# A change to a kernel

A Trainium2 kernel in raw Bass for eight cores. Each change is traced through the code before it is run; then its result is given, and at the end why.

## The inputs

From the reference program:

~~~python
kernel_name = 'mk_seq_preln_d1_jaxref_1024_8058e7'
def setup_inputs(seed: int = 0):
    np.random.seed(seed)
    _w = jnp.asarray
    def _L0_attn_setup():
        import jax, jax.numpy as jnp
        import numpy as np
        import math
        HIDDEN = 1024
        HEADS = 16
        HEAD_DIM = HIDDEN // HEADS
        NUM_FEATURES = 64
        B, N = (4, 4096)
        def _feature_map(x, rf):
            proj = jnp.einsum('bhnd,fd->bhnf', x, rf) / jnp.sqrt(jnp.float32(NUM_FEATURES))
            norm = jnp.linalg.norm(x, axis=-1, keepdims=True)
            return jnp.exp(proj - norm)
        key = jax.random.key(seed)
        ks = jax.random.split(key, 5)
        x = jax.random.normal(ks[0], (B, N, HIDDEN), dtype=jnp.float32)
        w_qkv = jax.random.normal(ks[1], (3 * HIDDEN, HIDDEN), dtype=jnp.float32) / math.sqrt(HIDDEN)
        w_out = jax.random.normal(ks[2], (HIDDEN, HIDDEN), dtype=jnp.float32) / math.sqrt(HIDDEN)
        b_out = jnp.zeros((HIDDEN,), dtype=jnp.float32)
        random_features = jax.random.normal(ks[3], (NUM_FEATURES, HEAD_DIM), dtype=jnp.float32)
        return {'x': x, 'w_qkv': w_qkv, 'w_out': w_out, 'b_out': b_out, 'random_features': random_features}
    _L0_attn_in = _L0_attn_setup()
    def _L0_ffn_setup():
        import jax, jax.numpy as jnp
        import numpy as np
        HIDDEN = 1024
        INTER = 4096
        key = jax.random.key(seed)
        k1, k2, k3, k4, k5 = jax.random.split(key, 5)
        hidden_states = jax.random.normal(k1, (4, 2048, HIDDEN), dtype=jnp.float32)
        W1 = jax.random.normal(k2, (HIDDEN, INTER), dtype=jnp.float32) * (1.0 / np.sqrt(HIDDEN))
        b1 = jax.random.normal(k3, (INTER,), dtype=jnp.float32) * 0.02
        W2 = jax.random.normal(k4, (INTER, HIDDEN), dtype=jnp.float32) * (1.0 / np.sqrt(INTER))
        b2 = jax.random.normal(k5, (HIDDEN,), dtype=jnp.float32) * 0.02
        return {'hidden_states': hidden_states, 'W1': W1, 'b1': b1, 'W2': W2, 'b2': b2}
    _L0_ffn_in = _L0_ffn_setup()
    _d = {
        "L0_attn_x": _L0_attn_in["x"],
        "L0_attn_w_qkv": _L0_attn_in["w_qkv"],
        "L0_attn_w_out": _L0_attn_in["w_out"],
        "L0_attn_b_out": _L0_attn_in["b_out"],
        "L0_attn_random_features": _L0_attn_in["random_features"],
        "L0_ffn_W1": _L0_ffn_in["W1"],
        "L0_ffn_b1": _L0_ffn_in["b1"],
        "L0_ffn_W2": _L0_ffn_in["W2"],
        "L0_ffn_b2": _L0_ffn_in["b2"],
    }
    _x0 = _d["L0_attn_x"]
    _d["L0_attn_x"] = jax.random.normal(jax.random.fold_in(jax.random.key(seed), 1), (8, 2048, 1024), dtype=_x0.dtype)
    del _x0
    return _d
~~~

## The kernel

This version passes the check below.

~~~python
import math
import numpy as np
from contextlib import ExitStack
import concourse.bass as bass
import concourse.mybir as mybir
from concourse.bass_utils import run_bass_kernel_spmd
F32 = mybir.dt.float32
BF16 = mybir.dt.bfloat16
AF = mybir.ActivationFunctionType
OP = mybir.AluOpType
NCORES = 8
D = 1024
T = 2048
INTER = 4096
NT = T // 128
NC = 4
def build_nc():
    nc = bass.Bass("TRN2", target_bir_lowering=False)
    x_h = nc.dram_tensor("x", [T, D], F32, kind="ExternalInput").ap()
    wq_h = nc.dram_tensor("wq", [2 * 128, 4096], F32, kind="ExternalInput").ap()
    wk_h = nc.dram_tensor("wk", [8 * 128, 1024], F32, kind="ExternalInput").ap()
    wv_h = nc.dram_tensor("wv", [2 * 128, 4096], F32, kind="ExternalInput").ap()
    wo_h = nc.dram_tensor("wo", [2 * 128, 4096], F32, kind="ExternalInput").ap()
    w1_h = nc.dram_tensor("w1", [8 * 128, 4096], F32, kind="ExternalInput").ap()
    w2_h = nc.dram_tensor("w2", [8 * 128, 4096], F32, kind="ExternalInput").ap()
    id_h = nc.dram_tensor("ident", [128, 128], F32, kind="ExternalInput").ap()
    rf2_h = nc.dram_tensor("rf2", [128, 128], F32, kind="ExternalInput").ap()
    obk_h = nc.dram_tensor("obk", [128, 128], F32, kind="ExternalInput").ap()
    nqw_h = nc.dram_tensor("nqw", [128, 64], F32, kind="ExternalInput").ap()
    exp_h = nc.dram_tensor("expf", [128, 1024], F32, kind="ExternalInput").ap()
    bout_h = nc.dram_tensor("bout", [128, 1024], F32, kind="ExternalInput").ap()
    b1_h = nc.dram_tensor("b1", [128, 32], F32, kind="ExternalInput").ap()
    b2_h = nc.dram_tensor("b2", [128, 1024], F32, kind="ExternalInput").ap()
    out_h = nc.dram_tensor("out", [T, D], F32, kind="ExternalOutput").ap()
    es = ExitStack()
    with es:
        def sbuf(n, sh, dt, stack=es):
            return stack.enter_context(nc.sbuf_tensor(n, sh, dt))
        def sem(n):
            return es.enter_context(nc.semaphore(n))
        xr = sbuf("xr", [128, NT * 1024], F32)
        uT = sbuf("uT", [128, NC * 4096], BF16)
        cst = sbuf("cst", [128, 4], F32)
        b1s = sbuf("b1_sb", [128, 32], F32)
        bias = sbuf("bias_rows", [128, 1024], F32)
        ident = sbuf("ident_bf", [128, 128], BF16)
        rf2b = sbuf("rf2_bf", [128, 128], BF16)
        obkb = sbuf("obk_bf", [128, 128], BF16)
        onec = sbuf("onec_bf", [128, 8], BF16)
        nqwb = sbuf("nqw_bf", [128, 64], BF16)
        expfb = sbuf("expf_bf", [128, 1024], BF16)
        ssb = sbuf("s_sb", [128, 8], F32)
        bnst = [sbuf(f"bnst{i}", [128, 12], F32) for i in range(2)]
        mv = sbuf("mv", [128, 2 * 32], F32)
        lnv = sbuf("lnv", [128, 32], F32)
        rstd = sbuf("rstd", [128, 32], F32)
        nkl = sbuf("nkl", [128, 64], F32)
        nk = [sbuf(f"nk{i}", [128, 64], F32) for i in range(NC)]
        ub = [sbuf(f"ub{i}", [128, 1024], BF16) for i in range(2)]
        esq = ExitStack()
        kb2 = sbuf("k2", [128, 4096], BF16, esq)
        kqa = sbuf("ksq_a", [128, 4096], BF16, esq)
        esq.close()
        wqb = sbuf("wq_bf", [128, 8192], BF16)
        esw = ExitStack()
        kb0 = sbuf("k0", [128, 4096], BF16, esw)
        kb1 = sbuf("k1", [128, 4096], BF16, esw)
        esw.close()
        wob = sbuf("wo_bf", [128, 8192], BF16)
        esx = ExitStack()
        wkb = sbuf("wk_bf", [128, 8192], BF16, esx)
        wvb = sbuf("wv_bf", [128, 8192], BF16, esx)
        esx.close()
        esx = ExitStack()
        qp = [sbuf(f"qp{i}", [128, 4096], BF16, esx) for i in range(2)]
        kvb = sbuf("KV_bf", [128, 1024], BF16, esx)
        scols = sbuf("s_cols", [128, 256], BF16, esx)
        rE = sbuf("rE", [128, 512], F32, esx)
        rL = sbuf("rL", [128, 512], F32, esx)
        rRb = sbuf("rRb", [128, 512], BF16, esx)
        ubx = [sbuf(f"ubx{i}", [128, 1024], BF16, esx) for i in range(2)]
        esx.close()
        w2c = [sbuf(f"w2_c{i}", [128, 4096], BF16) for i in range(2)]
        h_odd = sbuf("h_odd", [128, 8192], BF16)
        esy = ExitStack()
        kb3 = sbuf("k3", [128, 4096], BF16, esy)
        kqb = sbuf("ksq_b", [128, 4096], BF16, esy)
        esy.close()
        w2a = [sbuf(f"w2_a{i}", [128, 4096], BF16) for i in range(2)]
        esz = ExitStack()
        kpre = [sbuf(f"kpre{i}", [128, 1024], F32, esz) for i in range(2)]
        kp = [sbuf(f"kp{i}", [128, 1024], BF16, esz) for i in range(2)]
        vb = [sbuf(f"v{i}", [128, 1024], BF16, esz) for i in range(2)]
        esz.close()
        w1a = [sbuf(f"w1_a{i}", [128, 4096], BF16) for i in range(2)]
        ub2 = ub + ubx
        kb, kq = [kb0, kb1, kb2, kb3], [kqa, kqb]
        q_c, sqq = kb3, kqb
        h = [wqb, h_odd]
        W1s = [w1a, [wob[:, 0:4096], wob[:, 4096:8192]]]
        W2s = [w2a, w2c]
        esp = ExitStack()
        Tb = [esp.enter_context(nc.psum_tensor(f"T{i}", [128, 1024], BF16)) for i in range(8)]
        esp.close()
        PP = [es.enter_context(nc.psum_tensor(f"P{i}", [128, 1024], F32)) for i in range(4)]
        def bank(i):
            return PP[i // 2][:, (i % 2) * 512:(i % 2 + 1) * 512]
        TBK = [2 + n % 2 for n in range(16)]
        m_x = [sem(f"x_in{g}") for g in range(NT)]
        m_id, m_rf, m_ob, m_nw, m_ex, m_b1, m_bo, m_b2 = [
            sem(n + "_in") for n in ("ident", "rf", "obk", "nqw", "expf", "b1", "bout", "b2")]
        m_wk = [sem(f"wk_in{i}") for i in range(8)]
        m_wv = [sem(f"wv_in{i}") for i in range(2)]
        m_wq = [sem(f"wq_in{i}") for i in range(2)]
        m_wo = [sem(f"wo_in{i}") for i in range(2)]
        m_w1 = [sem(f"w1_in{i}") for i in range(8)]
        m_w2 = [sem(f"w2_in{i}") for i in range(8)]
        m_tr = [sem(f"tr_in{c}") for c in range(NC)]
        m_out = sem("out_done")
        p_t, p_k, p_nk, p_v, p_p, p_kv, p_ks = [
            sem("pe_" + n) for n in ("tr", "k", "nk", "v", "projk", "kv", "ksum")]
        p_q, p_pj, p_nq, p_den, p_rb, p_m, p_wo, p_h, p_o = [
            sem("pe_" + n) for n in ("q", "projq", "nq", "den", "rb", "m", "wo", "h", "o")]
        a_lnv, a_rs, a_ut, a_k, a_nkl, a_nk, a_kp, a_v, a_kvb, a_q, a_qp, a_rl, a_re, a_rE, a_rn, a_rr, a_m, a_h = [
            sem("act_" + n) for n in ("lnv", "rstd", "uT", "k", "nkl", "nk", "kp", "v", "kvb", "q", "qp", "rl",
                                      "re", "rE", "rn", "rr", "m", "h")]
        a_warm = sem("act_table")
        d_id = sem("dve_ident")
        d_wz = sem("dve_warm")
        d_init, d_bn, d_mv, d_u, d_sk, d_kpre, d_ss, d_kz, d_kvb, d_sc, d_sq, d_rD, d_qs, d_m, d_x, d_o = [
            sem("dve_" + n) for n in ("init", "bn", "mv", "u", "sqk", "kpre", "ksum", "kvzero", "kvb", "scols",
                                      "sqq", "rD", "qs", "m", "x", "o")]
        d_b1, d_b2 = sem("dve_bout"), sem("dve_b2")
        N_INIT = 4
        def kn(c, j, half=0):
            return c * 8 + j + 1 + (0 if c < 1 else 8 if c > 1 else 8 * half)
        def xt(g):
            return xr[:, g * 1024:(g + 1) * 1024]
        def sp_prog(s):
            def xload(g):
                s.dma_start(out=xt(g), in_=x_h[g * 128:(g + 1) * 128, :]).then_inc(m_x[g], 16)
            for g in range(4):
                xload(g)
            for g in range(4, 6):
                xload(g)
            s.wait_ge(m_wk[2], 16)
            for g in range(6, 8):
                xload(g)
            s.wait_ge(m_wk[6], 16)
            for g in range(8, 16):
                xload(g)
            s.wait_ge(d_id, 1)
            s.dma_start(out=bias[:], in_=bout_h).then_inc(m_bo, 16)
            s.dma_start(out=b1s[:], in_=b1_h).then_inc(m_b1, 16)
            s.wait_ge(d_b1, 16)
            s.dma_start(out=bias[:], in_=b2_h).then_inc(m_b2, 16)
            for g in range(NT):
                c = g // 4
                if g % 4 == 0:
                    s.wait_ge(p_q, c * 8 + 8)
                s.wait_ge(d_u, 16 + g + 1)
                s.dma_start(out=uT[:, c * 4096:(c + 1) * 4096].rearrange("p (d t) -> p d t", d=8)
                            [:, :, (g % 4) * 128:(g % 4 + 1) * 128], in_=ub2[g % 4][:],
                            transpose=True).then_inc(m_tr[c], 16)
            for n in range(15):
                s.wait_ge(d_o, 48 + n + 1)
                s.dma_start(out=out_h[n * 128:(n + 1) * 128, :], in_=xt(n)).then_inc(m_out, 16)
            for r in range(2):
                s.wait_ge(d_o, 64 + r)
                s.dma_start(out=out_h[15 * 128:16 * 128, r * 512:(r + 1) * 512],
                            in_=xr[:, 15 * 1024 + r * 512:15 * 1024 + (r + 1) * 512]).then_inc(m_out, 16)
            s.wait_ge(m_out, 17 * 16)
        def pool_prog(g):
            def load(out, in_, s):
                g.dma_start(out=out, in_=in_).then_inc(s, 16)
            g.wait_ge(m_x[0], 16)
            for j in range(8):
                load(wkb[:, j * 1024:(j + 1) * 1024], wk_h[j * 128:(j + 1) * 128, :], m_wk[j])
            load(obkb[:], obk_h, m_ob)
            load(rf2b[:], rf2_h, m_rf)
            g.wait_ge(m_x[13], 16)
            for i in range(2):
                load(wvb[:, i * 4096:(i + 1) * 4096], wv_h[i * 128:(i + 1) * 128, :], m_wv[i])
            load(expfb[:], exp_h, m_ex)
            load(nqwb[:], nqw_h, m_nw)
            g.wait_ge(p_nk, 3)
            load(wqb[:, 4096:8192], wq_h[128:256, :], m_wq[1])
            g.wait_ge(p_p, 8)
            for i in range(2):
                load(wob[:, i * 4096:(i + 1) * 4096], wo_h[i * 128:(i + 1) * 128, :], m_wo[i])
            g.wait_ge(p_p, 12)
            load(wqb[:, 0:4096], wq_h[0:128, :], m_wq[0])
            def w1(i, dst):
                load(dst, w1_h[i * 128:(i + 1) * 128, :], m_w1[i])
            def w2(i, dst):
                load(dst, w2_h[i * 128:(i + 1) * 128, :], m_w2[i])
            g.wait_ge(p_ks, 16)
            for i in range(2):
                w1(i, W1s[0][i][:])
            g.wait_ge(p_pj, 32)
            g.wait_ge(p_nq, 4)
            for i in range(2):
                w2(i, W2s[0][i][:])
            g.wait_ge(p_wo, 16)
            g.wait_ge(m_tr[3], 64)
            for i in range(2):
                w1(2 + i, W1s[1][i])
                w2(2 + i, W2s[1][i][:])
            for gp in range(2, 4):
                g.wait_ge(p_h, (gp - 1) * 16)
                for i in range(2):
                    w1(2 * gp + i, W1s[gp % 2][i][:] if gp % 2 == 0 else W1s[1][i])
                g.wait_ge(p_o, (gp - 1) * 16)
                for i in range(2):
                    w2(2 * gp + i, W2s[gp % 2][i][:])
        def pe_prog(t):
            free = {}
            def take(*banks):
                for b in banks:
                    for s, v in free.get(b, ()):
                        t.wait_ge(s, v)
            def tr(n):
                b = TBK[n]
                take(b)
                t.wait_ge(d_u, n + 1)
                for dc in range(8):
                    ins = t.transpose(Tb[b][:, dc * 128:(dc + 1) * 128], ub[n % 2][:, dc * 128:(dc + 1) * 128],
                                      ident[:])
                ins.then_inc(p_t, 1)
                free[b] = [(a_ut, n + 1)]
            def busy(count):
                for _ in range(count):
                    t.matmul(bank(7), kb3[:, 0:128], kb3[:, 0:512], start=True, stop=True)
            def kgroup(c, j, half=0):
                b = j % 2
                lo, w = (half * 256, 256) if c == 1 else (0, 512)
                take(b)
                if c == 0:
                    t.wait_ge(m_wk[j], 16)
                if j == 0 and c == 1:
                    t.wait_ge(a_ut, 6 + 2 * half)
                elif j == 0:
                    t.wait_ge(a_ut, 4 * c + 4)
                for dc in range(8):
                    at = c * 4096 + dc * 512 + lo
                    ins = t.matmul(bank(b)[:, 0:w], wkb[:, (j * 8 + dc) * 128:(j * 8 + dc + 1) * 128],
                                   uT[:, at:at + w], start=dc == 0, stop=dc == 7)
                ins.then_inc(p_k, 1)
                free[b] = [(a_k, kn(c, j, half))]
            def nkprod(c, b):
                take(b)
                if c == 0:
                    t.wait_ge(m_ob, 16)
                t.wait_ge(d_sk, kn(c, 7, 1))
                for s4 in range(4):
                    for j in range(8):
                        ins = t.matmul(bank(b)[:, s4 * 16:(s4 + 1) * 16],
                                       kq[c % 2][:, j * 512 + s4 * 128:j * 512 + (s4 + 1) * 128],
                                       obkb[:, 16 * j:16 * (j + 1)], start=j == 0, stop=j == 7)
                ins.then_inc(p_nk, 1)
                free[b] = [(a_nkl, c + 1)]
            def vprod(g):
                c, s4 = g // 4, g % 4
                for r in range(2):
                    b = 4 + r
                    take(b)
                    for dc in range(8):
                        if g == 0 and r == 0 and dc % 4 == 0:
                            t.wait_ge(m_wv[dc // 4], 16)
                        ins = t.matmul(bank(b), uT[:, c * 4096 + dc * 512 + s4 * 128:
                                                   c * 4096 + dc * 512 + (s4 + 1) * 128],
                                       wvb[:, dc * 1024 + r * 512:dc * 1024 + (r + 1) * 512],
                                       start=dc == 0, stop=dc == 7)
                    ins.then_inc(p_v, 1)
                    free[b] = [(a_v, 2 * g + r + 1)]
            def projk(g):
                c, s4 = g // 4, g % 4
                take(2, 3)
                if g == 0:
                    t.wait_ge(m_rf, 16)
                t.wait_ge(a_k, kn(c, 7, 1))
                for p in range(8):
                    ins = t.matmul(PP[1][:, p * 128:(p + 1) * 128],
                                   kb[c][:, p * 512 + s4 * 128:p * 512 + (s4 + 1) * 128], rf2b[:],
                                   start=True, stop=True)
                ins.then_inc(p_p, 1)
                free[2] = free[3] = [(d_kpre, g + 1)]
            def kvks(g, b):
                t.wait_ge(a_kp, g + 1)
                t.wait_ge(a_v, 2 * g + 2)
                for p in range(8):
                    ins = t.matmul(PP[3][:, p * 128:(p + 1) * 128], vb[g % 2][:, p * 128:(p + 1) * 128],
                                   kp[g % 2][:, p * 128:(p + 1) * 128],
                                   start=g == 0 and p % 4 == 0, stop=g == NT - 1, skip_group_check=True)
                ins.then_inc(p_kv, 1)
                take(b)
                for p in range(8):
                    ins = t.matmul(bank(b)[:, p:p + 1], kp[g % 2][:, p * 128:(p + 1) * 128], onec[:, 0:1],
                                   start=True, stop=True)
                ins.then_inc(p_ks, 1)
                free[b] = [(d_ss, g + 1)]
            def kstage(c):
                if c == 1:
                    for j in range(8):
                        kgroup(1, j, 0)
                        if j in (2, 5):
                            tr(6 + j // 5)
                    nkprod(0, 4)
                    for j in range(8):
                        kgroup(1, j, 1)
                        if j in (1, 2, 4, 5):
                            tr(8 + (1, 2, 4, 5).index(j))
                    return
                for j in range(8):
                    kgroup(c, j)
                    if c >= 2 and j == 1:
                        nkprod(c - 1, 4)
                    if c == 0 and j in (3, 5):
                        tr(4 + j // 5)
                    elif c == 2 and j % 2 == 0:
                        tr(12 + j // 2)
            def sstage(c):
                for s4 in range(4):
                    g = 4 * c + s4
                    vprod(g)
                    if g == 0:
                        nkprod(3, 0)
                    projk(g)
                    if g > 0:
                        kvks(g - 1, 1)
            def projq(c, p):
                b = 2 + p % 2
                take(b)
                t.wait_ge(a_q, c * 8 + p + 1)
                t.matmul(bank(b), rf2b[:], q_c[:, p * 512:(p + 1) * 512], start=True, stop=True).then_inc(p_pj, 1)
                free[b] = [(a_qp, c * 8 + p + 1)]
            def nqprod(c):
                take(2)
                if c == 0:
                    t.wait_ge(m_nw, 16)
                t.wait_ge(d_sq, c * 8 + 8)
                for a in range(2):
                    for i in range(4):
                        p = 2 * i + a
                        ins = t.matmul(bank(2)[32 * i:32 * (i + 1), :], nqwb[:, 32 * a:32 * (a + 1)],
                                       sqq[:, p * 512:(p + 1) * 512], start=a == 0, stop=a == 1,
                                       tile_position=(0, 32 * i))
                ins.then_inc(p_nq, 1)
                free[2] = [(a_rl, c + 1)]
            def den(c):
                take(3)
                t.wait_ge(a_qp, c * 8 + 8)
                if c == 0:
                    t.wait_ge(d_sc, 4)
                for a in range(2):
                    for i in range(4):
                        p = 2 * i + a
                        ins = t.matmul(bank(3)[32 * i:32 * (i + 1), :], scols[:, 32 * p:32 * (p + 1)],
                                       qp[c % 2][:, p * 512:(p + 1) * 512], start=a == 0, stop=a == 1,
                                       tile_position=(0, 32 * i))
                ins.then_inc(p_den, 1)
                free[3] = [(d_rD, c + 1)]
            def rb(c, p):
                b = 4 + p % 2
                take(b)
                if p == 0:
                    if c == 0:
                        t.wait_ge(m_ex, 16)
                    t.wait_ge(a_rr, c + 1)
                t.matmul(bank(b), expfb[:, p * 128:(p + 1) * 128], rRb[:], start=True, stop=True).then_inc(p_rb, 1)
                free[b] = [(d_qs, c * 8 + p + 1)]
            def mprod(p):
                take(6, 7)
                if p == 0:
                    t.wait_ge(a_kvb, 1)
                    t.wait_ge(d_kvb, 1)
                if p % 4 == 0:
                    t.wait_ge(m_wo[p // 4], 16)
                for r in range(2):
                    ins = t.matmul(bank(6 + r), kvb[:, p * 128:(p + 1) * 128],
                                   wob[:, p * 1024 + r * 512:p * 1024 + (r + 1) * 512], start=True, stop=True)
                ins.then_inc(p_m, 1)
                free[6] = free[7] = [(a_m, p + 1), (d_m, p + 1)]
            def wo(g, lo):
                c, s4 = g // 4, g % 4
                take(lo, lo + 1)
                if s4 == 0:
                    t.wait_ge(d_qs, c * 8 + 8)
                    if c == 0:
                        t.wait_ge(a_m, 8)
                        t.wait_ge(d_m, 8)
                for p in range(8):
                    for r in range(2):
                        ins = t.matmul(bank(lo + r), qp[c % 2][:, p * 512 + s4 * 128:p * 512 + (s4 + 1) * 128],
                                       wob[:, p * 1024 + r * 512:p * 1024 + (r + 1) * 512], start=p == 0, stop=p == 7)
                ins.then_inc(p_wo, 1)
                free[lo] = free[lo + 1] = [(d_x, g + 1)]
            def qstage(c):
                for j in range(8):
                    b = j % 2
                    take(b)
                    if c == 0 and j % 4 == 0:
                        t.wait_ge(m_wq[j // 4], 16)
                    for dc in range(8):
                        ins = t.matmul(bank(b), wqb[:, (j * 8 + dc) * 128:(j * 8 + dc + 1) * 128],
                                       uT[:, c * 4096 + dc * 512:c * 4096 + (dc + 1) * 512],
                                       start=dc == 0, stop=dc == 7)
                    ins.then_inc(p_q, 1)
                    free[b] = [(a_q, c * 8 + j + 1)]
                    if j > 0:
                        projq(c, j - 1)
                    if c == 0:
                        if j == 0:
                            kvks(NT - 1, 4)
                            free[6] = free[7] = [(a_kvb, 1), (d_kvb, 1)]
                        if j >= 3:
                            mprod(j - 3)
                    elif c == 1:
                        if j == 0:
                            den(0)
                        if j < 3:
                            mprod(5 + j)
                        if j >= 4:
                            rb(0, 2 * (j - 4))
                            rb(0, 2 * (j - 4) + 1)
                    else:
                        if 3 <= j <= 6:
                            rb(c - 1, 2 * (j - 3))
                            rb(c - 1, 2 * (j - 3) + 1)
                if c < 2:
                    projq(c, 7)
                    nqprod(c)
            def wostage(c):
                for s4 in range(4):
                    wo(4 * c + s4, 4 + 2 * (s4 % 2))
                    if s4 == 0 and c > 0:
                        projq(c + 1, 7)
                        nqprod(c + 1)
                    if s4 == 1:
                        den(c + 1)
            def ffn1(gp, th, ic):
                lo = 2 * ((ic + 1) % 2)
                take(lo, lo + 1)
                if ic % 4 == 0:
                    t.wait_ge(m_w1[2 * gp + ic // 4], 16)
                    if gp == 0 and ic == 0:
                        for c in range(2 * th, 2 * th + 2):
                            t.wait_ge(m_tr[c], 64)
                w = W1s[gp % 2][ic // 4]
                for dc in range(8):
                    for r in range(2):
                        ch = 2 * th + r
                        ins = t.matmul(bank(lo + r), w[:, (ic % 4) * 1024 + dc * 128:(ic % 4) * 1024 + (dc + 1) * 128],
                                       uT[:, ch * 4096 + dc * 512:ch * 4096 + (dc + 1) * 512],
                                       start=dc == 0, stop=dc == 7)
                ins.then_inc(p_h, 1)
                free[lo] = free[lo + 1] = [(a_h, (gp * 2 + th) * 8 + ic + 1)]
            def ffn2(gp, th, s8):
                blk = 2 * gp + th
                lo = 6 if s8 % 2 == 0 else 4
                last = gp == 3 and th == 1 and s8 == 7
                if s8 == 0:
                    for i in range(2):
                        t.wait_ge(m_w2[2 * gp + i], 16)
                    t.wait_ge(a_h, blk * 8 + 7)
                order = [(r, i) for r in range(2) for i in range(8)] if last else \
                        [(r, i) for i in range(8) for r in range(2)]
                take(lo, lo + 1)
                for r, i in order:
                    if s8 == 0 and i == 7:
                        t.wait_ge(a_h, blk * 8 + 8)
                    ins = t.matmul(bank(lo + r), h[blk % 2][:, i * 1024 + s8 * 128:i * 1024 + (s8 + 1) * 128],
                                   W2s[gp % 2][i // 4][:, (i % 4) * 1024 + r * 512:(i % 4) * 1024 + (r + 1) * 512],
                                   start=i == 0, stop=i == 7)
                    if last and i == 7:
                        ins.then_inc(p_o, 1)
                if not last:
                    ins.then_inc(p_o, 1)
                free[lo] = free[lo + 1] = [(d_o, blk * 8 + s8 + 1)]
            t.wait_ge(d_wz, 1)
            busy(30)
            t.wait_ge(d_id, 1)
            for n in range(4):
                tr(n)
                busy((8, 8, 5, 5)[n])
            t.wait_ge(d_init, N_INIT)
            for c in range(NC):
                kstage(c)
            for c in range(NC):
                sstage(c)
            qstage(0)
            for c in range(1, NC):
                qstage(c)
                wostage(c - 1)
            for ic in range(8):
                ffn1(0, 0, ic)
                if ic < 4:
                    rb(3, 2 * ic)
                    rb(3, 2 * ic + 1)
                else:
                    wo(12 + ic - 4, 4)
            for s8 in range(8):
                ffn2(0, 0, s8)
            for blk in range(1, 8):
                for ic in range(8):
                    ffn1(blk // 2, blk % 2, ic)
                for s8 in range(8):
                    ffn2(blk // 2, blk % 2, s8)
        def act_prog(s):
            def ln(n):
                s.wait_ge(d_mv, n + 1)
                s.activation(out=lnv[:, n:n + 1], in_=mv[:, 2 * n + 1:2 * n + 2], func=AF.Ln,
                             bias=cst[:, 0:1]).then_inc(a_lnv, 1)
                s.wait_ge(a_lnv, n + 1)
                s.activation(out=rstd[:, n:n + 1], in_=lnv[:, n:n + 1], func=AF.Exp, scale=-0.5).then_inc(a_rs, 1)
            def ut(n):
                c, s4 = n // 4, n % 4
                s.wait_ge(p_t, n + 1)
                s.copy(out=uT[:, c * 4096:(c + 1) * 4096].rearrange("p (d t) -> p d t", d=8)[:, :, s4 * 128:
                                                                                              (s4 + 1) * 128],
                       in_=Tb[TBK[n]].ap().rearrange("p (d t) -> p d t", d=8)).then_inc(a_ut, 1)
            def kcopy(c, j, half=0):
                lo, w = (half * 256, 256) if c == 1 else (0, 512)
                s.wait_ge(p_k, kn(c, j, half))
                s.copy(out=kb[c][:, j * 512 + lo:j * 512 + lo + w], in_=bank(j % 2)[:, 0:w]).then_inc(a_k, 1)
            def nkrows(c):
                s.wait_ge(p_nk, c + 1)
                if c > 0:
                    s.wait_ge(a_nk, c)
                s.activation(out=nkl[:], in_=bank(4 if c < 3 else 0)[:, 0:64], func=AF.Ln).then_inc(a_nkl, 1)
                s.wait_ge(a_nkl, c + 1)
                s.activation(out=nk[c][:], in_=nkl[:], func=AF.Exp, scale=0.5).then_inc(a_nk, 1)
            def kstage(c):
                if c == 0:
                    for j in range(8):
                        kcopy(0, j)
                        if j in (2, 4, 6):
                            ln(3 + j // 2)
                        if j in (3, 5):
                            ut(4 + j // 5)
                elif c == 1:
                    for j in range(8):
                        kcopy(1, j, 0)
                        if j in (0, 4):
                            ln(7 + j // 4)
                        if j in (2, 5):
                            ut(6 + j // 5)
                    nkrows(0)
                    ln(9)
                    for j in range(8):
                        kcopy(1, j, 1)
                        if j in (1, 2, 4, 5):
                            ut(8 + (1, 2, 4, 5).index(j))
                        if j in (1, 3, 6):
                            ln(10 + (1, 3, 6).index(j))
                else:
                    for j in range(8):
                        if c == 2 and j == 0:
                            ln(13)
                        kcopy(c, j)
                        if j == 1:
                            nkrows(c - 1)
                        if c == 2 and j in (2, 4):
                            ln(13 + j // 2)
                        if c == 2 and j % 2 == 0:
                            ut(12 + j // 2)
            def sstage(c):
                for s4 in range(4):
                    g = 4 * c + s4
                    for r in range(2):
                        s.wait_ge(p_v, 2 * g + r + 1)
                        if g >= 2:
                            s.wait_ge(p_kv, g - 1)
                        s.copy(out=vb[g % 2][:, r * 512:(r + 1) * 512], in_=bank(4 + r)).then_inc(a_v, 1)
                    if g == 0:
                        nkrows(3)
                    s.wait_ge(d_kpre, g + 1)
                    if g >= 2:
                        s.wait_ge(p_ks, g - 1)
                    s.activation(out=kp[g % 2][:], in_=kpre[g % 2][:], func=AF.Exp).then_inc(a_kp, 1)
            def qcopy(c, j):
                s.wait_ge(p_q, c * 8 + j + 1)
                s.copy(out=q_c[:, j * 512:(j + 1) * 512], in_=bank(j % 2)).then_inc(a_q, 1)
            def qexp(c, p):
                s.wait_ge(p_pj, c * 8 + p + 1)
                s.activation(out=qp[c % 2][:, p * 512:(p + 1) * 512], in_=bank(2 + p % 2), func=AF.Exp,
                             scale=0.125).then_inc(a_qp, 1)
            def mcopy(p):
                s.wait_ge(p_m, p + 1)
                s.copy(out=wob[:, p * 1024:p * 1024 + 512], in_=bank(6)).then_inc(a_m, 1)
            def rows(c):
                s.wait_ge(p_nq, c + 1)
                if c > 0:
                    s.wait_ge(a_rn, c)
                s.activation(out=rE[:], in_=bank(2), func=AF.Ln).then_inc(a_rl, 1)
                s.wait_ge(a_rl, c + 1)
                s.activation(out=rL[:], in_=rE[:], func=AF.Exp, scale=0.5).then_inc(a_re, 1)
                s.wait_ge(a_re, c + 1)
                s.activation(out=rE[:], in_=rL[:], func=AF.Exp, bias=cst[:, 1:2]).then_inc(a_rE, 1)
            def recip(c):
                s.wait_ge(d_rD, c + 1)
                s.activation(out=rL[:], in_=rE[:], func=AF.Ln).then_inc(a_rn, 1)
                s.wait_ge(a_rn, c + 1)
                if c > 0:
                    s.wait_ge(p_rb, 8 * c)
                s.activation(out=rRb[:], in_=rL[:], func=AF.Exp, scale=-1.0).then_inc(a_rr, 1)
            def qstage(c):
                for j in range(8):
                    qcopy(c, j)
                    if c == 0 and j == 0:
                        s.wait_ge(p_kv, NT)
                        s.wait_ge(d_kz, 2)
                        s.copy(out=kvb[0:64, :].rearrange("p (a f) -> p a f", a=8)[:, :, 0:64],
                               in_=PP[3][0:64, :].rearrange("p (a f) -> p a f", a=8)[:, :, 0:64]).then_inc(a_kvb, 1)
                    if c == 1 and j == 0:
                        rows(0)
                    if c >= 2 and j == 0:
                        ln(16 + 4 * (c - 2) + 3)
                    if j > 0:
                        qexp(c, j - 1)
                    if c == 0 and j >= 3:
                        mcopy(j - 3)
                    if c == 1 and j < 3:
                        mcopy(5 + j)
                    if c == 1 and j == 1:
                        recip(0)
                if c < 2:
                    qexp(c, 7)
            def wostage(c):
                n0 = 16 + 4 * c
                if c > 0:
                    qexp(c + 1, 7)
                rows(c + 1)
                ln(n0)
                ln(n0 + 1)
                recip(c + 1)
                ln(n0 + 2)
            def hidden(gp, th, ic):
                blk = 2 * gp + th
                s.wait_ge(p_h, blk * 8 + ic + 1)
                if blk >= 2 and ic == 0:
                    s.wait_ge(p_o, (blk - 1) * 8)
                i = 8 * gp + ic
                s.activation(out=h[blk % 2][:, ic * 1024:(ic + 1) * 1024], in_=PP[(ic + 1) % 2][:], func=AF.Relu,
                             bias=b1s[:, i:i + 1]).then_inc(a_h, 1)
            s.dma_start(out=bias[:, 0:128], in_=id_h).then_inc(m_id, 16)
            s.wait_ge(d_init, N_INIT)
            s.activation(out=lnv[:, 31:32], in_=cst[:, 0:1], func=AF.Ln).then_inc(a_warm, 1)
            ln(0)
            ln(1)
            ut(0)
            ln(2)
            ut(1)
            ln(3)
            ut(2)
            ut(3)
            for c in range(NC):
                kstage(c)
            for c in range(NC):
                sstage(c)
            qstage(0)
            for c in range(1, NC):
                qstage(c)
                wostage(c - 1)
            s.wait_ge(m_b1, 16)
            hidden(0, 0, 0)
            ln(27)
            hidden(0, 0, 1)
            hidden(0, 0, 2)
            hidden(0, 0, 3)
            hidden(0, 0, 4)
            ln(28)
            hidden(0, 0, 5)
            ln(29)
            hidden(0, 0, 6)
            hidden(0, 0, 7)
            ln(30)
            s.wait_ge(a_warm, 1)
            ln(31)
            for blk in range(1, 8):
                for ic in range(8):
                    hidden(blk // 2, blk % 2, ic)
        def dve_prog(v):
            def stats(n):
                x = xt(n % 16)
                if n < 16:
                    v.wait_ge(m_x[n], 16)
                else:
                    v.wait_ge(d_x, n - 16 + 1)
                if n >= 2:
                    v.wait_ge(d_mv, n - 1)
                for r in range(2):
                    v.bn_stats(bnst[n % 2][:, 6 * r:6 * (r + 1)], x[:, r * 512:(r + 1) * 512]).then_inc(d_bn, 1)
                v.wait_ge(d_bn, 2 * n + 2)
                v.bn_aggr(mv[:, 2 * n:2 * n + 2], bnst[n % 2].ap().rearrange("p (a b) -> p a b", a=2)
                          ).then_inc(d_mv, 1)
            def norm(n):
                v.wait_ge(a_rs, n + 1)
                if n >= 20:
                    if n % 4 == 0:
                        v.wait_ge(m_tr[(n - 20) // 4], 64)
                elif 2 <= n < 18:
                    v.wait_ge(p_t, n - 1)
                u = ub[n % 2] if n < 16 else ub2[n % 4]
                v.tensor_scalar(out=u[:], in0=xt(n % 16), scalar1=mv[:, 2 * n:2 * n + 1],
                                scalar2=rstd[:, n:n + 1], op0=OP.subtract, op1=OP.mult).then_inc(d_u, 1)
            def sqk(c, j, half=0):
                lo, w = (half * 256, 256) if c == 1 else (0, 512)
                v.wait_ge(a_k, kn(c, j, half))
                src = kb[c][:, j * 512 + lo:j * 512 + lo + w]
                v.tensor_mul(kq[c % 2][:, j * 512 + lo:j * 512 + lo + w], src, src).then_inc(d_sk, 1)
            def ksum(g, b):
                v.wait_ge(p_ks, g + 1)
                if g > 0:
                    v.wait_ge(d_ss, g)
                v.tensor_add(ssb[:], ssb[:], bank(b)[:, 0:8]).then_inc(d_ss, 1)
            def kstage(c):
                if c == 0:
                    stats(4)
                    sqk(0, 0)
                    norm(4)
                    stats(5)
                    sqk(0, 1)
                    norm(5)
                    sqk(0, 2)
                    stats(6)
                    sqk(0, 3)
                    norm(6)
                    sqk(0, 4)
                    stats(7)
                    sqk(0, 5)
                    norm(7)
                    sqk(0, 6)
                    sqk(0, 7)
                elif c == 1:
                    stats(8)
                    sqk(1, 0)
                    norm(8)
                    sqk(1, 1)
                    stats(9)
                    sqk(1, 2)
                    norm(9)
                    sqk(1, 3)
                    stats(10)
                    for j in range(4, 8):
                        sqk(1, j)
                    norm(10)
                    stats(11)
                    sqk(1, 0, 1)
                    sqk(1, 1, 1)
                    norm(11)
                    for j in range(2, 5):
                        sqk(1, j, 1)
                    stats(12)
                    sqk(1, 5, 1)
                    norm(12)
                    sqk(1, 6, 1)
                    sqk(1, 7, 1)
                else:
                    for j in range(8):
                        if c == 2 and j in (0, 2, 4):
                            stats(13 + j // 2)
                        sqk(c, j)
                        if c == 2 and j in (0, 2, 4):
                            norm(13 + j // 2)
            def sstage(c):
                for s4 in range(4):
                    g = 4 * c + s4
                    v.wait_ge(p_p, g + 1)
                    v.wait_ge(a_nk, c + 1)
                    if g >= 2:
                        v.wait_ge(a_kp, g - 1)
                    v.scalar_tensor_tensor(
                        out=kpre[g % 2].ap().rearrange("p (a f) -> p a f", a=16),
                        in0=PP[1].ap().rearrange("p (a f) -> p a f", a=16), scalar=0.125,
                        in1=nk[c][:, s4 * 16:(s4 + 1) * 16][:, :, None].broadcast_to([128, 16, 64]),
                        op0=OP.mult, op1=OP.subtract).then_inc(d_kpre, 1)
                    if g > 0:
                        ksum(g - 1, 1)
                    if g == 0:
                        v.wait_ge(m_bo, 16)
                    v.tensor_add(xt(g), xt(g), bias[:]).then_inc(d_b1, 1)
            def sqq_(c, j):
                v.wait_ge(a_q, c * 8 + j + 1)
                src = q_c[:, j * 512:(j + 1) * 512]
                v.tensor_mul(sqq[:, j * 512:(j + 1) * 512], src, src).then_inc(d_sq, 1)
            def mcopy(p):
                v.wait_ge(p_m, p + 1)
                v.tensor_copy(wob[:, p * 1024 + 512:(p + 1) * 1024], bank(7)).then_inc(d_m, 1)
            def denom(c):
                v.wait_ge(p_den, c + 1)
                v.wait_ge(a_rE, c + 1)
                v.tensor_add(rE[:], rE[:], bank(3)).then_inc(d_rD, 1)
            def qscale(c, p):
                v.wait_ge(p_rb, c * 8 + p + 1)
                f = qp[c % 2][:, p * 512:(p + 1) * 512]
                v.tensor_mul(f, bank(4 + p % 2), f).then_inc(d_qs, 1)
            def resid(g, lo):
                v.wait_ge(p_wo, g + 1)
                v.wait_ge(d_b1, g + 1)
                v.tensor_add(xt(g), xt(g), PP[lo // 2][:]).then_inc(d_x, 1)
            def qstage(c):
                if c == 0:
                    v.wait_ge(p_v, 2 * NT)
                    v.memset(kvb[:], 0.0).then_inc(d_kz, 1)
                    v.memset(scols[:], 0.0).then_inc(d_kz, 1)
                for j in range(8):
                    sqq_(c, j)
                    if c == 0:
                        if j == 0:
                            v.wait_ge(p_kv, NT)
                            v.wait_ge(d_kz, 2)
                            v.tensor_copy(kvb[64:128, :].rearrange("p (a f) -> p a f", a=8)[:, :, 64:128],
                                          PP[3][64:128, :].rearrange("p (a f) -> p a f", a=8)[:, :, 64:128]
                                          ).then_inc(d_kvb, 1)
                            ksum(NT - 1, 4)
                            v.wait_ge(d_ss, NT)
                            sc_v = scols.ap().rearrange("p (i a r h) -> p i a r h", i=4, a=2, r=8)
                            for a in range(2):
                                for u in range(2):
                                    lo = 64 * u
                                    src = ssb[lo:lo + 64, :].rearrange("p (i a) -> p i a", a=2)[:, :, a:a + 1]
                                    v.tensor_copy(sc_v[lo:lo + 64, :, a, :, 2 * a + u],
                                                  src.broadcast_to([64, 4, 8])).then_inc(d_sc, 1)
                        if j >= 3:
                            mcopy(j - 3)
                    elif c == 1:
                        if j == 0:
                            denom(0)
                        if j < 3:
                            mcopy(5 + j)
                        if j >= 4:
                            qscale(0, 2 * (j - 4))
                            qscale(0, 2 * (j - 4) + 1)
                    else:
                        if j < 2:
                            norm(16 + 4 * (c - 2) + 2 + j)
                        if 3 <= j <= 6:
                            qscale(c - 1, 2 * (j - 3))
                            qscale(c - 1, 2 * (j - 3) + 1)
            def wostage(c):
                n0 = 16 + 4 * c
                resid(4 * c, 4)
                stats(n0)
                resid(4 * c + 1, 6)
                stats(n0 + 1)
                norm(n0)
                denom(c + 1)
                resid(4 * c + 2, 4)
                stats(n0 + 2)
                norm(n0 + 1)
                resid(4 * c + 3, 6)
                stats(n0 + 3)
            def accum(blk, s8):
                g = (blk % 2) * 8 + s8
                lo = 6 if s8 % 2 == 0 else 4
                if blk < 2:
                    v.wait_ge(d_x, g + 1)
                elif blk < 4:
                    v.wait_ge(d_b2, g + 1)
                else:
                    v.wait_ge(d_o, (blk - 2) * 8 + s8 + 1)
                if blk == 7 and s8 == 7:
                    for r in range(2):
                        v.wait_ge(p_o, blk * 8 + s8 + 1 + r)
                        x = xr[:, g * 1024 + r * 512:g * 1024 + (r + 1) * 512]
                        v.tensor_add(x, x, bank(lo + r)).then_inc(d_o, 1)
                else:
                    v.wait_ge(p_o, blk * 8 + s8 + 1)
                    v.tensor_add(xt(g), xt(g), PP[lo // 2][:]).then_inc(d_o, 1)
            v.memset(kb3[:, 0:512], 0.0).then_inc(d_wz, 1)
            v.memset(cst[:, 0:1], 1e-5).then_inc(d_init, 1)
            v.memset(cst[:, 1:2], math.log(1e-6)).then_inc(d_init, 1)
            v.memset(onec[:], 1.0).then_inc(d_init, 1)
            v.memset(ssb[:], 0.0).then_inc(d_init, 1)
            stats(0)
            v.wait_ge(m_id, 16)
            v.tensor_copy(ident[:], bias[:, 0:128]).then_inc(d_id, 1)
            stats(1)
            norm(0)
            stats(2)
            norm(1)
            stats(3)
            norm(2)
            norm(3)
            v.wait_ge(d_init, N_INIT)
            for c in range(NC):
                kstage(c)
            for c in range(NC):
                sstage(c)
            qstage(0)
            for c in range(1, NC):
                qstage(c)
                wostage(c - 1)
            norm(26)
            norm(27)
            for p in range(8):
                qscale(3, p)
            resid(12, 4)
            stats(28)
            resid(13, 4)
            stats(29)
            norm(28)
            resid(14, 4)
            stats(30)
            norm(29)
            resid(15, 4)
            stats(31)
            norm(30)
            norm(31)
            for blk in range(8):
                if blk == 2:
                    v.wait_ge(m_b2, 16)
                    for g in range(NT):
                        v.wait_ge(d_o, g + 1)
                        v.tensor_add(xt(g), xt(g), bias[:]).then_inc(d_b2, 1)
                for s8 in range(8):
                    accum(blk, s8)
        with nc.Block() as block:
            block.tensor(pe_prog)
            block.scalar(act_prog)
            block.vector(dve_prog)
            block.gpsimd(pool_prog)
            block.sync(sp_prog)
    return nc
def kernel(L0_attn_x, L0_attn_w_qkv, L0_attn_w_out, L0_attn_b_out,
           L0_attn_random_features, L0_ffn_W1, L0_ffn_b1, L0_ffn_W2, L0_ffn_b2):
    x = np.asarray(L0_attn_x, dtype=np.float32)
    wqkv = np.asarray(L0_attn_w_qkv, np.float32)
    wout = np.asarray(L0_attn_w_out, np.float32)
    w1 = np.asarray(L0_ffn_W1, np.float32)
    w2 = np.asarray(L0_ffn_W2, np.float32)
    rf = np.asarray(L0_attn_random_features, np.float32)
    b_out = np.asarray(L0_attn_b_out, np.float32)
    b1 = np.asarray(L0_ffn_b1, np.float32)
    b2 = np.asarray(L0_ffn_b2, np.float32)
    def blocks(w):
        return np.ascontiguousarray(w.reshape(8, 128, 8, 128).transpose(3, 0, 2, 1).reshape(128, 8192))
    wq_h = blocks(wqkv[0:1024])
    wk_h = blocks(wqkv[1024:2048])
    wv_h = np.ascontiguousarray(wqkv[2048:3072].reshape(1024, 8, 128).transpose(2, 1, 0).reshape(128, 8192))
    wo_h = np.ascontiguousarray(wout.reshape(1024, 8, 128).transpose(2, 1, 0).reshape(128, 8192))
    w1_h = np.ascontiguousarray(w1.reshape(8, 128, 8, 4, 128).transpose(1, 2, 3, 0, 4).reshape(128, 32768))
    w2_h = np.ascontiguousarray(w2.reshape(32, 128, 1024).transpose(1, 0, 2).reshape(128, 32768))
    rf2 = np.zeros((128, 128), np.float32)
    rf2[0:64, 0:64] = rf.T
    rf2[64:128, 64:128] = rf.T
    obk = np.zeros((128, 128), np.float32)
    nqw = np.zeros((128, 64), np.float32)
    for a in range(2):
        for r in range(8):
            nqw[0:64, 32 * a + 4 * r + 2 * a] = 1.0
            nqw[64:128, 32 * a + 4 * r + 2 * a + 1] = 1.0
    expf = np.zeros((128, 1024), np.float32)
    for p in range(8):
        obk[0:64, 16 * p + 2 * p] = 1.0
        obk[64:128, 16 * p + 2 * p + 1] = 1.0
        row = 32 * (p // 2) + 2 * (p % 2)
        expf[row, p * 128:p * 128 + 64] = 1.0
        expf[row + 1, p * 128 + 64:(p + 1) * 128] = 1.0
    bout_h = np.ascontiguousarray(np.broadcast_to(b_out[None, :], (128, 1024)))
    b2_h = np.ascontiguousarray(np.broadcast_to(b2[None, :], (128, 1024)))
    b1_h = np.ascontiguousarray(b1.reshape(32, 128).T)
    def pieces(w, n):
        return np.ascontiguousarray(w.reshape(128, n, -1).transpose(1, 0, 2).reshape(n * 128, -1))
    wq_h, wv_h, wo_h = pieces(wq_h, 2), pieces(wv_h, 2), pieces(wo_h, 2)
    wk_h, w1_h, w2_h = pieces(wk_h, 8), pieces(w1_h, 8), pieces(w2_h, 8)
    nc = build_nc()
    in_maps = []
    for c in range(NCORES):
        in_maps.append({
            "x": np.ascontiguousarray(x[c]),
            "wq": wq_h, "wk": wk_h, "wv": wv_h, "wo": wo_h, "w1": w1_h, "w2": w2_h,
            "ident": np.eye(128, dtype=np.float32), "rf2": rf2, "obk": obk, "nqw": nqw, "expf": expf,
            "bout": bout_h, "b1": b1_h, "b2": b2_h,
        })
    res = run_bass_kernel_spmd(nc, in_maps, core_ids=list(range(NCORES)))
    out = np.stack([r["out"] for r in res.results], axis=0)
    return out
~~~

## The check

Each version is built for the chip and then run in the instruction-level simulator with its race detector on. The run must end, and the outputs must be finite and agree with the reference within bounds. A version can fail by a data race, a semaphore race, a deadlock, NaN or inf, wrong values, a read of memory that it has not written, or a refusal by the build. The simulator fills memory that was never written with NaN and refuses most reads of bytes that still belong to an earlier tile. The race detector takes semaphore waits and drains, with what follows from them, as order. Queue order serves between TensorE's matmuls and transposes, except in the row-tile case below; on another engine it does not order a compute instruction's write after an earlier compute instruction's read, whatever the distance. It also counts as data races, when nothing orders them, two engines on one PSUM bank and 32-partition quadrant, reads included; two matmuls from different row tiles of one tiling mode into one bank and quadrant; and two Pool instructions in which different Q7 cores both read or both write the same 16 partitions, the cores being counted from each operand's start partition. A wait on an engine's compute instruction covers its earlier compute instructions. Most reads of SBUF or PSUM bytes last written under another tensor's name are refused, padding included.

## Change 1, to the kernel above

~~~diff
--- before.py
+++ after.py
@@ -410,30 +410,26 @@
                     if j > 0:
                         projq(c, j - 1)
                     if c == 0:
-                        if j == 0:
+                        if j == 1:
                             kvks(NT - 1, 4)
                             free[6] = free[7] = [(a_kvb, 1), (d_kvb, 1)]
                         if j >= 3:
                             mprod(j - 3)
                     elif c == 1:
                         if j == 0:
+                            projq(0, 7)
+                            nqprod(0)
+                        if j == 1:
                             den(0)
                         if j < 3:
                             mprod(5 + j)
-                        if j >= 4:
-                            rb(0, 2 * (j - 4))
-                            rb(0, 2 * (j - 4) + 1)
-                    else:
-                        if 3 <= j <= 6:
-                            rb(c - 1, 2 * (j - 3))
-                            rb(c - 1, 2 * (j - 3) + 1)
-                if c < 2:
-                    projq(c, 7)
-                    nqprod(c)
+                    if c >= 1 and 3 <= j <= 6:
+                        rb(c - 1, 2 * (j - 3))
+                        rb(c - 1, 2 * (j - 3) + 1)
             def wostage(c):
                 for s4 in range(4):
                     wo(4 * c + s4, 4 + 2 * (s4 % 2))
-                    if s4 == 0 and c > 0:
+                    if s4 == 0:
                         projq(c + 1, 7)
                         nqprod(c + 1)
                     if s4 == 1:
@@ -607,12 +603,13 @@
             def qstage(c):
                 for j in range(8):
                     qcopy(c, j)
-                    if c == 0 and j == 0:
+                    if c == 0 and j == 1:
                         s.wait_ge(p_kv, NT)
                         s.wait_ge(d_kz, 2)
                         s.copy(out=kvb[0:64, :].rearrange("p (a f) -> p a f", a=8)[:, :, 0:64],
                                in_=PP[3][0:64, :].rearrange("p (a f) -> p a f", a=8)[:, :, 0:64]).then_inc(a_kvb, 1)
                     if c == 1 and j == 0:
+                        qexp(0, 7)
                         rows(0)
                     if c >= 2 and j == 0:
                         ln(16 + 4 * (c - 2) + 3)
@@ -622,14 +619,11 @@
                         mcopy(j - 3)
                     if c == 1 and j < 3:
                         mcopy(5 + j)
-                    if c == 1 and j == 1:
+                    if c == 1 and j == 2:
                         recip(0)
-                if c < 2:
-                    qexp(c, 7)
             def wostage(c):
                 n0 = 16 + 4 * c
-                if c > 0:
-                    qexp(c + 1, 7)
+                qexp(c + 1, 7)
                 rows(c + 1)
                 ln(n0)
                 ln(n0 + 1)
@@ -782,6 +776,8 @@
                     v.tensor_add(xt(g), xt(g), bias[:]).then_inc(d_b1, 1)
             def sqq_(c, j):
                 v.wait_ge(a_q, c * 8 + j + 1)
+                if c == 1 and j == 0:
+                    v.wait_ge(p_nq, 1)
                 src = q_c[:, j * 512:(j + 1) * 512]
                 v.tensor_mul(sqq[:, j * 512:(j + 1) * 512], src, src).then_inc(d_sq, 1)
             def mcopy(p):
@@ -807,7 +803,7 @@
                 for j in range(8):
                     sqq_(c, j)
                     if c == 0:
-                        if j == 0:
+                        if j == 1:
                             v.wait_ge(p_kv, NT)
                             v.wait_ge(d_kz, 2)
                             v.tensor_copy(kvb[64:128, :].rearrange("p (a f) -> p a f", a=8)[:, :, 64:128],
@@ -825,19 +821,15 @@
                         if j >= 3:
                             mcopy(j - 3)
                     elif c == 1:
-                        if j == 0:
-                            denom(0)
                         if j < 3:
                             mcopy(5 + j)
-                        if j >= 4:
-                            qscale(0, 2 * (j - 4))
-                            qscale(0, 2 * (j - 4) + 1)
-                    else:
-                        if j < 2:
-                            norm(16 + 4 * (c - 2) + 2 + j)
-                        if 3 <= j <= 6:
-                            qscale(c - 1, 2 * (j - 3))
-                            qscale(c - 1, 2 * (j - 3) + 1)
+                        if j == 1:
+                            denom(0)
+                    elif j < 2:
+                        norm(16 + 4 * (c - 2) + 2 + j)
+                    if c >= 1 and 3 <= j <= 6:
+                        qscale(c - 1, 2 * (j - 3))
+                        qscale(c - 1, 2 * (j - 3) + 1)
             def wostage(c):
                 n0 = 16 + 4 * c
                 resid(4 * c, 4)
~~~

### Trace

1. The diff, hunk by hunk.
 - PE `qstage`: `kvks(15, 4)` (PP[3], bank 4) moves from j=0 to j=1 of c=0. `projq(0,7)` (bank 3) and `nqprod(0)` (bank 2) move from the end of c=0 to j=0 of c=1, after that trip's q group. `den(0)` moves to j=1. The `rb(0,*)` pairs move from j=4..7 to 3..6.
 - PE `wostage`: `projq(c+1,7)`/`nqprod(c+1)` now also run for c=0.
 - ACT: the kvb copy moves to j=1, `qexp(0,7)` sits before `rows(0)`, `recip(0)` moves to j=2, and `qexp(1,7)` moves to `wostage(0)`.
 - DVE: `sqq_(1,0)` gains `v.wait_ge(p_nq, 1)`. The kvb/ksum/scols block moves to j=1, `denom(0)` to j=1 after `mcopy(6)`, and `qscale(0,*)` to j=3..6.

2. PE qstage(0).
 - At j=0 only the q group runs on bank 0, and p_q becomes 1.
 - At j=1 the q group on bank 1 takes (d_ss,15). `projq(0,0)` takes bank 2 at (d_kpre,16) and a_q 1. `kvks(15,4)` then waits a_kp 16 and a_v 32, and takes bank 4 at (a_v,31).
 - ACT at j=1 does `qcopy(0,1)` on p_q 2, then waits p_kv 16 and d_kz 2. DVE at j=1 does `sqq_(0,1)`, then p_kv 16, the kvb copy, and `ksum(15,4)` on p_ks 16. None of PE's waits up to kvks needs anything later than these, so no cycle arises.
 - The two evacuations of PP[3] use partitions 0:64 and 64:128, which are different quadrants.
 - `mprod(0)` at j=3 takes banks 6 and 7 at (a_kvb,1),(d_kvb,1), set at j=1. Closed.

3. Does the delayed kvks collide with a load over vb/kp? `w1a` lies over the `esz` tensors, and Pool waits `p_ks, 16` before those loads. That increment comes from this very kvks. Closed. `kvb` and `scols` lie over `wvb`; their memsets still wait `p_v, 2 * NT`.

4. qstage(1), j=0 on PE.
 - The q group takes bank 0 at (a_q,7) and raises p_q to 9.
 - `projq(0,7)`: b=3, take (a_qp,6) from projq(0,5), wait a_q 8.
 - `nqprod(0)`: bank 2 at (a_qp,7) from projq(0,6), wait d_sq 8.
 - `mprod(5)`: a_m 5, d_m 5. ACT and DVE both do `mcopy(4)` at j=7 of c=0, on p_m 5.
 - All are satisfied from work already issued.

5. Is q_c safe when ACT's `qcopy(1,0)` writes columns 0:512? Previously p_q 9 followed nqprod(0), hence d_sq 8; now it does not.
 - The earlier readers are `projq(0,0)`, on PE before the group of p_q 9 and so covered, and DVE's `sqq_(0,0)`.
 - For the latter, `mprod(0)` waits `d_kvb, 1`. That increment is issued on DVE after `sqq_(0,1)`, and a wait on an engine's compute instruction covers its earlier compute instructions. `mprod(0)` precedes the q group of c=1 on PE, so p_q 9 carries the read.
 - In fact `mprod(4)` takes d_m 4, which follows `sqq_(0,6)`.
 - `qcopy(1,1)` needs p_q 10, after `nqprod(0)` and d_sq 8, so slots 1..7 are covered, including sqq_(0,7) and projq(0,7). Closed by the d_kvb wait for slot 0.

6. Is sqq overwritten while nqprod(0) reads it? `sqq_(1,0)` now waits `p_nq, 1`, raised by nqprod's last matmul, and later trips follow. The wait makes DVE depend on PE's q(1,0), projq(0,7) and nqprod(0). Those need a_q 8, a_qp 7 and d_sq 8, all from c=0. No cycle.

7. Middle of qstage(1), banks 2 and 3.
 - ACT at j=0: qcopy(1,0), then `qexp(0,7)` on p_pj 8 reads bank 3, giving a_qp 8. `rows(0)` on p_nq 1 reads bank 2, giving a_rl 1, then a_rE 1. `mcopy(5)` follows.
 - PE at j=1: q(1,1), `projq(1,0)` on bank 2 taking (a_rl,1), with a_q 9. `den(0)` on bank 3 takes a_qp 8 and d_sc 4, then sets free[3]=(d_rD,1). `mprod(6)` needs a_m 6 and d_m 6.
 - DVE at j=0: sqq_(1,0), mcopy(5) on p_m 6. At j=1: sqq_(1,1) on a_q 10, mcopy(6) on p_m 7, denom(0) on p_den 1 and a_rE 1.
 - PE at j=2: q(1,2), then `projq(1,1)` takes d_rD 1. This denom sits behind mcopy(6), whose p_m 7 was raised at PE j=1, before the take. No cycle.
 - ACT at j=1: qcopy, qexp(1,0) on p_pj 9, mcopy(6). At j=2: qexp(1,1), mcopy(7) on p_m 8, recip(0) on d_rD 1.

8. The rb pairs.
 - PE at j=3: q(1,3), projq(1,2) on bank 2 at a_qp 9, then `rb(0,0)` on bank 4 at (d_ss,16) and `rb(0,1)` on bank 5 at (a_v,32), with a_rr 1 from ACT's j=2.
 - ACT reaches recip(0) without needing p_rb, since c=0.
 - DVE `qscale(0,0)` on p_rb 1 writes qp[0]. PE's den(0) read lies before that rb, and den waited a_qp 8, so ACT's writes are ordered too.
 - The last pair, rb(0,6) and (0,7), comes at j=6. d_qs reaches 8, matching `wo(0,4)`'s wait and take.

9. wostage(0).
 - PE: wo(0,4), then projq(1,7) on bank 3 at a_qp 14 and a_q 16. nqprod(1) takes bank 2 at a_qp 15 and d_sq 16. wo(1,6) takes (a_m,8),(d_m,8). `den(1)` takes bank 3 at a_qp 16.
 - ACT: qexp(1,7) on p_pj 16, rows(1) on p_nq 2 and a_rn 1, ln(16), ln(17), recip(1) on d_rD 2.
 - DVE: resid(0), stats(16), resid(1), stats(17), norm(16), then denom(1). Its p_den 2 and a_rE 2 come from earlier work, and resid(2) comes after. ACT's ln waits are met by stats(16) and stats(17). No cycle.

10. Does rL or rE get overwritten early by rows(1)? rE is guarded by `a_rn` 1. rL was read by recip(0)'s last activation, a_rr 1. PE's rb(0,0) waited a_rr 1 before nqprod(1), and p_nq 2 brings that back to ACT before the write of rL. In recip(0) itself, rL's last read (a_rE 1) is carried by denom's wait and d_rD 1.

11. Removed tails for c=1. `qcopy(2,0)` on p_q 17 still follows nqprod(1) in wostage(0), hence d_sq 16. `sqq_(2,0)` follows `denom(1)`'s p_den 2, which is after nqprod(1). qexp(2,*) writes qp[0] on p_pj 17 and later, after wo(0..3). For c=2 and 3 the order is unchanged, so w2a's `p_pj 32` and `p_nq 4` still cover kb3 and kqb.

12. Counts: p_pj 32, a_qp 32, p_nq 4, p_den 4, p_rb 32 and d_qs 32 all keep their totals and order of c and p. Each counter still has one incrementing engine. The instructions are existing ones with unchanged operands, so legality is unaffected.

13. Weighing: no fault found. The riskiest new access is ACT's `qcopy(1,0)` over q_c slot 0 ahead of nqprod(0), closed by `t.wait_ge(d_kvb, 1)` in `mprod(0)`. The sqq overwrite is closed by the added `v.wait_ge(p_nq, 1)`. The forecast is a pass.

Verdict before the run: it passes the check (chance of passing: 92 in 100).

### Result

The version passed the check. It also gave the right result on a Trainium2 chip.

## Why change 1 passed

A near version failed with a data race:

~~~text
RaceCondition: Single-core race (core 0)
WRITE(ksq_b) without proper synchronization with prior op READ(ksq_b) which is PE instruction #1363, but this WRITE is only synchronized with PE instructions through #1361.
Prior Instruction I-1684 :  PE Matmult out=[dt.float32@P1_set:[[1024, 32], [1, 512]]] in=[dt.bfloat16@ksq_b_set:[[4096, 128], [1, 512]], dt.bfloat16@nqw_bf_set:[[64, 128], [1, 32]]] start_tensor_calc=True stop_tensor_calc=False tile_size=(128, 32) tile_position=(0, 0) 
[cut]
~~~

From that version to this one:

~~~diff
--- before.py
+++ after.py
@@ -777,4 +777,6 @@
             def sqq_(c, j):
                 v.wait_ge(a_q, c * 8 + j + 1)
+                if c == 1 and j == 0:
+                    v.wait_ge(p_nq, 1)
                 src = q_c[:, j * 512:(j + 1) * 512]
                 v.tensor_mul(sqq[:, j * 512:(j + 1) * 512], src, src).then_inc(d_sq, 1)
~~~

The easiest place to break was `sqq`. The change puts `nqprod(0)` behind the q group of c=1, j=0. So p_q 9, and the `a_q` 9 that `qcopy(1,0)` raises from it, no longer cover the reads of `sqq`. `v.wait_ge(p_nq, 1)` makes DVE wait for nqprod's last matmul, which covers its earlier ones.

The near version differs only by lacking that wait and its guard, `if c == 1 and j == 0:`. Its message names a PE read of ksq_b (`sqq`) with nqw_bf, 32 columns, start True, stop False, tile_position (0, 0): the a=0, i=0 matmul, which reads slot p=0. The write's own line is cut off, but after `nqprod(0)` only `sqq_` writes ksq_b, and without the added wait `sqq_(1,0)` is the only such write whose `a_q` wait reaches no further than the q group of c=1, j=0. "Through #1361" against #1363 fits the q group's last matmul, then `projq(0,7)`, then this read, if only matmuls are counted.

Later trips need no wait of their own: `a_q` 10 follows p_q 10, issued after `nqprod(0)`. In the kernel before the change `nqprod(0)` preceded the q group of c=1, so p_q 9 covered it.

The deciding rule is the stated check: semaphore waits give order, and a wait on an engine's compute instruction covers its earlier compute instructions. The wait closes no cycle, since `nqprod(0)` and the c=1, j=0 q group ahead of it on PE wait for nothing that ACT or DVE does in c=1.

The trace in hindsight. The forecast was right. Step 6 decided it: it asked whether `sqq` is overwritten while `nqprod(0)` reads it, and closed that with `p_nq, 1`, the wait whose absence gives the near version's race. Step 13 ranked `qcopy(1,0)` over q_c as riskiest and `sqq` second; both closing lines hold. For q_c slot 0, `mprod(0)` waits d_kvb 1, issued on DVE after `sqq_(0,1)`, ahead of p_q 9. The recounted values (a_qp 6, 7, 14, 15; d_ss 15, 16; a_v 31, 32; d_rD 1) agree with the code. No step rests on left-out lines. The simulator pass settles the deadlock doubts of steps 4, 6, 7 and 9 there; the chip run gave the right result.

To carry over. When a matmul group that reads a reused buffer is moved behind the instruction whose semaphore released that buffer's next writer, check that the writer has a wait that covers the moved reader, and that this reader needs nothing from that writer.
